# A change to a kernel

A Trainium2 kernel in raw Bass. Each change is traced through the code before it is run; then its result is given, and at the end why.

## The inputs

From the reference program:

~~~python
kernel_name = 'mk_seq_preln_d1_jaxref_r4_332231'
_drawn_inputs = setup_inputs
def setup_inputs(seed: int=0):
    np.random.seed(seed)
    _w = jnp.asarray
    def _L0_attn_setup():
        import jax, jax.numpy as jnp
        import numpy as np
        B, S, QD = (2, 1024, 512)
        H, D = (32, 64)
        INNER = H * D
        key = jax.random.key(seed)
        ks = jax.random.split(key, 6)
        scale = 1.0 / np.sqrt(QD)
        return {'hidden_states': jax.random.normal(ks[0], (B, S, QD), dtype=jnp.float32), 'Wq': jax.random.normal(ks[1], (QD, INNER), dtype=jnp.float32) * scale, 'Wk': jax.random.normal(ks[2], (QD, INNER), dtype=jnp.float32) * scale, 'Wv': jax.random.normal(ks[3], (QD, INNER), dtype=jnp.float32) * scale, 'Wo': jax.random.normal(ks[4], (INNER, QD), dtype=jnp.float32) * (1.0 / np.sqrt(INNER)), 'bo': jax.random.normal(ks[5], (QD,), dtype=jnp.float32) * 0.01}
    _L0_attn_in = _L0_attn_setup()
    def _L0_ffn_setup():
        import jax, jax.numpy as jnp
        import numpy as np
        E, TOP_K, D, H = (8, 2, 512, 352)
        B, S = (2, 512)
        key = jax.random.key(seed)
        ks = jax.random.split(key, 8)
        x = jax.random.normal(ks[0], (B, S, D), dtype=jnp.float32)
        gate_w = jax.random.normal(ks[1], (E, D), dtype=jnp.float32) * (1.0 / np.sqrt(D))
        gate_b = jax.random.normal(ks[2], (E,), dtype=jnp.float32) * 0.01
        bias = jnp.zeros((E,), dtype=jnp.float32)
        w1 = jax.random.normal(ks[3], (E, H, D), dtype=jnp.float32) * (1.0 / np.sqrt(D))
        b1 = jax.random.normal(ks[4], (E, H), dtype=jnp.float32) * 0.01
        w2 = jax.random.normal(ks[5], (E, D, H), dtype=jnp.float32) * (1.0 / np.sqrt(H))
        b2 = jax.random.normal(ks[6], (E, D), dtype=jnp.float32) * 0.01
        return {'x': x, 'gate_w': gate_w, 'gate_b': gate_b, 'bias': bias, 'w1': w1, 'b1': b1, 'w2': w2, 'b2': b2}
    _L0_ffn_in = _L0_ffn_setup()
    _d = {'L0_attn_hidden_states': _L0_attn_in['hidden_states'], 'L0_attn_Wq': _L0_attn_in['Wq'], 'L0_attn_Wk': _L0_attn_in['Wk'], 'L0_attn_Wv': _L0_attn_in['Wv'], 'L0_attn_Wo': _L0_attn_in['Wo'], 'L0_attn_bo': _L0_attn_in['bo'], 'L0_ffn_gate_w': _L0_ffn_in['gate_w'], 'L0_ffn_gate_b': _L0_ffn_in['gate_b'], 'L0_ffn_bias': _L0_ffn_in['bias'], 'L0_ffn_w1': _L0_ffn_in['w1'], 'L0_ffn_b1': _L0_ffn_in['b1'], 'L0_ffn_w2': _L0_ffn_in['w2'], 'L0_ffn_b2': _L0_ffn_in['b2']}
    _x0 = _d['L0_attn_hidden_states']
    _d['L0_attn_hidden_states'] = jax.random.normal(jax.random.fold_in(jax.random.key(seed), 1), (1, 2048, 512), dtype=_x0.dtype)
    del _x0
    return _d
def setup_inputs(seed=0):
    import zlib
    import numpy as np
    out = dict(_drawn_inputs(seed))
    spreads = {'L0_ffn_bias': (0.0, 0.1)}
    factors = {'L0_ffn_b1': 8.0, 'L0_ffn_b2': 8.0}
    for name, (base, spread) in spreads.items():
        noise = np.random.default_rng([zlib.crc32(name.encode()), seed]).standard_normal(out[name].shape)
        drawn = base * np.exp(spread * noise) if base else spread * noise
        out[name] = jnp.asarray(drawn.astype(out[name].dtype))
    for name, factor in factors.items():
        out[name] = (out[name] * factor).astype(out[name].dtype)
    return out
~~~

## The kernel

This version passes the check below. Parts that the changes do not touch are left out, as marked.

~~~python
from contextlib import ExitStack
import concourse.bass as bass
from concourse import mybir
F32 = mybir.dt.float32
F32R = mybir.dt.float32r
BF16 = mybir.dt.bfloat16
F16 = mybir.dt.float16
I32 = mybir.dt.int32
U32 = mybir.dt.uint32
ALU = mybir.AluOpType
ACT = mybir.ActivationFunctionType
AX_X = mybir.AxisListType.X
ds = bass.ds
P = 128
T = 2048
D = 512
INNER = 2048
# ... lines 18 to 20 left out
CW = 512
NC = INNER // CW
# ... lines 23 to 39 left out
def block_kernel(nc, x, Wq, Wk, Wv, Wo, bo, gate_w, gate_b, gbias, w1, b1, w2, b2, out):
# ... lines 41 to 51 left out
    xnT_hi = sb("xnT_hi", 2 * D, 128 * KB, F32R)
    xnT_lo = sb("xnT_lo", 2 * D, 132 * KB, F32R)
# ... lines 54 to 75 left out
    wq_hi = [sb(f"wq_hi{c}", FB * CW, WQ_HI[c] * KB, F32R) for c in range(NC)]
    wq_lo = [sb(f"wq_lo{c}", FB * CW, WQ_LO[c] * KB, F32R) for c in range(NC)]
# ... lines 78 to 82 left out
    x_in = sb("x_in", D, 170 * KB)
# ... lines 84 to 87 left out
    gw_b = sb("gw_b", 5 * D, 180 * KB)
    gw_late = sb("gw_late", 3 * D, 190 * KB)
# ... lines 90 to 148 left out
    before = small_sb("before", P, BF16)
# ... lines 150 to 179 left out
    with ExitStack() as ctx:
# ... lines 181 to 186 left out
        pT = pb("pT", 1)
# ... lines 188 to 191 left out
        s_gw = sem("s_gw")
# ... lines 193 to 197 left out
        s_wq = [sem(f"s_wq{i}") for i in range(NC)]
# ... lines 199 to 216 left out
        xnT_put = sem("xnT_put")
        xnT_ready = sem("xnT_ready")
        xnT_hi_ready = sem("xnT_hi_ready")
        xnT_lo_ready = sem("xnT_lo_ready")
# ... lines 221 to 245 left out
        wq_lo_ready = sem("wq_lo_ready")
# ... lines 247 to 254 left out
        s_xin = sem("s_xin")
        xb_ready = sem("xb_ready")
# ... lines 257 to 271 left out
        s_w1a = sem("s_w1a")
# ... lines 273 to 343 left out
        gw_bank = (pA[:, 0:512], pA[:, 512:1024], gw_late[:, 2 * D:3 * D])
# ... lines 345 to 347 left out
        def _(sp):
# ... lines 349 to 351 left out
            for g in range(4):
# ... lines 353 to 357 left out
                if g == 0:
                    sp.dma_start(b1_in[:, :], b1).then_inc(s_b, 16)
                    sp.dma_start(b2_in[:, :], b2.rearrange("e (f n) -> (e f) n", n=P)).then_inc(s_b, 16)
                    sp.dma_start(gw_in[:, :], gate_w).then_inc(s_b, 16)
            sp.dma_start(bo_b[:, :], bo.partition_broadcast(P)).then_inc(s_small, 16)
            sp.dma_start(gb_b[:, :], gate_b.partition_broadcast(P)).then_inc(s_small, 16)
            sp.dma_start(gb2_b[:, :], gbias.partition_broadcast(P)).then_inc(s_small, 16)
            for c in range(1, NC):
# ... lines 366 to 370 left out
            def load_pair(n, b):
                sp.dma_start(wv_in[:, b * D:(b + 1) * D].rearrange("p (f n) -> p f n", f=FB),
                             Wv[:, ds(n * P, P)].rearrange("(f p) n -> p f n", p=P)).then_inc(s_wv[b], 16)
                sp.dma_start(wo_in[:, b * D:(b + 1) * D], Wo[ds(n * P, P), :]).then_inc(s_wv[b], 16)
            load_pair(0, 0)
            load_pair(1, 1)
            sp.wait_ge(wk_lo_ready, NC * FB)
            load_wq(0)
            sp.wait_ge(xnT_ready, NT)
            for g in range(4):
                sp.dma_start(xnT_dram[4 * g:4 * g + 4].rearrange("t p n -> p t n"),
                             xnT[:, 4 * g * D:4 * (g + 1) * D].rearrange("p (t n) -> p t n", t=4)
                             ).then_inc(xnT_stored, 16)
            with sp.Fori(1, NP // 2 - 2) as h:
                for b in range(2):
                    sp.wait_ge(m_put, 2 * h + (b - 1))
                    load_pair(2 * h + b, b)
            def last_pair(n):
                sp.wait_ge(m_put, n - 1)
                load_pair(n, n % 2)
            def next_wq(c):
                sp.wait_ge(wq_hi_ready, 2 * c)
                sp.wait_ge(wq_lo_ready, 2 * c)
                load_wq(c)
            last_pair(NP - 4)
            next_wq(1)
            next_wq(2)
            last_pair(NP - 3)
            last_pair(NP - 2)
            next_wq(3)
            last_pair(NP - 1)
            sp.wait_ge(c_hi_ready, NP)
            sp.wait_ge(c_lo_ready, NP)
            sp.wait_ge(xnT_stored, 64)
            sp.dma_start(xnT_in[:, :], xnT_dram[2]).then_inc(s_xnTin, 16)
            sp.dma_start(x_in[:, :], x[0:P, :]).then_inc(s_xin, 16)
            sp.wait_ge(m_put, NP)
            sp.wait_ge(m_lo_ready, NP)
            sp.wait_ge(meta_src_ready, 1)
            sp.dma_start(meta_rows[0:P, :], meta_src[:, :]).then_inc(meta_filled, 16)
            sp.dma_start(meta_rows[P:MROWS, :], meta_src[0:MROWS - P, :]).then_inc(meta_filled, 16)
            sp.wait_ge(zero_ready, 1)
            sp.dma_start(out[T:T + P, :], zero[:, :]).then_inc(dump_stored, 16)
            sp.dma_start(xn2_dram[T:T + P, :], zero[:, :]).then_inc(dump_stored, 16)
# ... lines 415 to 432 stand in the diff
                sp.dma_start(x_in[:, :], x[ds((t + 1) * P, P), :]).then_inc(s_xin, 16)
                sp.wait_ge(xn2_ready, t)
# ... lines 435 to 440 stand in the diff
                tile_io(t)
            tile_io(NT - 2)
            def load_w2(e):
                sp.dma_start(w2_in[e][:, :].rearrange("p (f n) -> p f n", f=FB)[:, :, 0:H],
                             w2[e].rearrange("(f p) n -> p f n", p=P)).then_inc(s_w2[e], 16)
            sp.wait_ge(q_put, NC * NT - 3)
            load_w1(6, 10, s_w1b)
            sp.wait_ge(q_put, NC * NT - 2)
            load_w1(10, 14, s_w1b)
            sp.wait_ge(x2_ready, NT - 1)
            sp.dma_start(out[(NT - 2) * P:(NT - 1) * P, :], x2[:, :]).then_inc(x2_stored, 16)
            sp.wait_ge(xn2_ready, NT - 1)
            sp.dma_start(xn2_dram[(NT - 2) * P:(NT - 1) * P, :], xn2[:, :]).then_inc(xn2_stored, 16)
            sp.wait_ge(q_put, NC * NT - 1)
            load_w1(14, 15, s_w1b)
            sp.wait_ge(q_put, NC * NT)
            load_w1(15, 16, s_w1c)
            load_w2(0)
            load_w2(1)
            sp.wait_ge(dots_done, E * (NT - 2))
            load_w1(17, W1T, s_w1c)
            sp.wait_ge(o_put, NC * NT)
            load_w1(16, 17, s_w1c)
            sp.wait_ge(x2_ready, NT)
            sp.dma_start(out[(NT - 1) * P:NT * P, :], x2[:, :]).then_inc(x2_stored, 16)
            sp.wait_ge(xn2_ready, NT)
            sp.dma_start(xn2_dram[(NT - 1) * P:NT * P, :], xn2[:, :]).then_inc(xn2_stored, 16)
            sp.wait_ge(w_sub_put, 4)
            sp.wait_ge(xn2T_put, 2)
            sp.wait_ge(x2_stored, 16 * NT)
            sp.wait_ge(xn2_stored, 16 * NT)
            for e in range(2, 6):
                load_w2(e)
            sp.wait_ge(w_put, W1T)
            sp.wait_ge(w_sub_put, W1_SUBS)
            for e in range(6, E):
                load_w2(e)
            sp.wait_ge(s_add[0], 16 * (NS // 2 + 1))
            sp.wait_ge(s_add[1], 16 * (NS // 2))
            sp.wait_ge(x2_stored, 16 * NT)
            sp.wait_ge(dump_stored, 32)
        @block.gpsimd
        def _(pool):
            pool.memset(ident[:, :], 1.0).then_inc(pool_own, 1)
# ... lines 485 to 522 left out
            def put_xb(t):
                pool.wait_ge(s_xin, 16 * t + 16)
                if not (isinstance(t, int) and t == 0):
                    pool.wait_ge(x2_ready, t)
                pool.tensor_tensor(xb[:, :], x_in[:, :], bo_b[:, :], ALU.add).then_inc(xb_ready, 1)
# ... lines 528 to 623 left out
            pool.wait_ge(q_put, NC * NT)
# ... lines 625 to 638 left out
            pool.wait_ge(qs_ready, NC * NT)
            pool.wait_ge(o_put, NC * NT)
# ... lines 641 to 683 left out
            gather(1)
            for i in range(2, 5):
                gather(i)
            for i in range(NS):
                if i + 5 < NS:
                    gather(i + 5)
                add_out(i)
        @block.scalar
        def _(act):
            def split_wk(c, b):
                if c == 0:
                    act.wait_ge(s_wk0[b], 16)
                else:
                    act.wait_ge(s_wk, 16 * c)
                at_ = (c * FB + b) * CW
                nc.scalar.copy(wk_hi[:, at_:at_ + CW], wk_in[:, b * CW:(b + 1) * CW]).then_inc(wk_hi_ready, 1)
            def sqrt_var(t):
                act.wait_ge(var_ready, t + 1)
                nc.scalar.activation(rs[:, 0:1], mv[:, 1:2], ACT.Sqrt, bias=eps[:, :]).then_inc(sqrt_ready, 1)
            def put_xnT(t):
                act.wait_ge(xnT_put, t + 1)
                nc.scalar.copy(xnT[:, ds(t * D, D)], pT[:, :]).then_inc(xnT_ready, 1)
            def split_xnT(n, t, b):
                if isinstance(n, int) and n < 2:
                    act.wait_ge(xnT_ready, n + 1)
                else:
                    act.wait_ge(kproj_done, n - 1)
                    act.nop(nofuse=True)
                nc.scalar.copy(xnT_hi[:, b * D:(b + 1) * D], xnT[:, ds(t * D, D)]).then_inc(xnT_hi_ready, 1)
            def split_xn(n, t, b):
                if not (isinstance(n, int) and n < 2):
                    act.wait_ge(a_done, n - 1)
                nc.scalar.copy(xn_hi[:, b * D:(b + 1) * D], xn[:, ds(t * D, D)]).then_inc(xn_hi_ready, 1)
            def split_k(n, b):
                act.wait_ge(kproj_done, n + 1)
                if not (isinstance(n, int) and n < 2):
                    act.wait_ge(a_done, n - 1)
                nc.scalar.activation(k_hi[:, b * CW:(b + 1) * CW], pK[:, b * 512:(b + 1) * 512],
                                     ACT.Relu).then_inc(k_hi_ready, 1)
            def put_at(c):
                act.wait_ge(a_done, c * NT + NT)
                for b in range(2):
                    i = nc.scalar.copy(at[:, b * CW:(b + 1) * CW], pA[:, b * 512:(b + 1) * 512])
                i.then_inc(at_act, 1)
# ... lines 728 to 737 stand in the diff
            split_xn(0, 0, 0)
            split_k(0, 0)
            put_xnT(1)
            split_xnT(1, 1, 1)
            sqrt_var(2)
            act.wait_ge(bT_put, 1)
            nc.scalar.copy(b1T[:, 0:2 * E], pX[:, 32:32 + 2 * E])
            nc.scalar.copy(b1T[0:HR, 2 * E:3 * E], pX[0:HR, 32 + 2 * E:32 + 3 * E])
            nc.scalar.copy(gwT[:, :], pX[:, 96:128])
            nc.scalar.copy(b2T[:, :], pX[:, 64:96]).then_inc(bT_ready, 1)
            for n in range(NT):
                if n > 0:
                    split_k(n, n % 2)
                    act.wait_ge(xn_kept, n + 1)
                    split_xn(n, n, n % 2)
                for c, b in wk_blocks(n):
                    split_wk(c, b)
                if n + 2 < NT:
                    put_xnT(n + 2)
                    act.wait_ge(xnT_ready, n + 3)
                split_xnT(n + 2, (n + 2) % NT, n % 2)
                if n + 3 < NT:
                    sqrt_var(n + 3)
            split_xn(NT, 0, 0)
            put_at(0)
            def act_operands(n, b, loads):
                act.wait_ge(s_wv[b], loads)
                nc.scalar.copy(wv_hi[:, b * D:(b + 1) * D], wv_in[:, b * D:(b + 1) * D])
                nc.scalar.copy(wo_hi[:, b * D:(b + 1) * D], wo_in[:, b * D:(b + 1) * D]).then_inc(operands_hi, 1)
            def act_pair(n, j):
                nc.scalar.copy(blocks(at_hl)[:, :, 0:P], blocks(at)[:, :, j * P:(j + 1) * P])
                nc.scalar.copy(ks_hl[:, 0:P], kacc[:, ds(n * P, P)]).then_inc(c_hi_ready, 1)
            def act_part(n):
                act.wait_ge(kv_put, n + 1)
                nc.scalar.copy(part[:, :].rearrange("p (a n) -> p a n", a=2), halves(pT)[:, :, P:2 * P]).then_inc(part_ready, 1)
            def act_bd(n):
                act.wait_ge(kv_ready, n + 1)
                for h in range(2):
                    s = slice(h * HD, (h + 1) * HD)
                    i = nc.scalar.copy(bd_hi[s, s], kvT[s, s])
                i.then_inc(kv_hi_ready, 1)
            def act_kv(n):
                act_part(n)
                act_bd(n)
            def act_m(n):
                act.wait_ge(m_put, n + 1)
                nc.scalar.copy(m_hi[:, ds(n * D, D)], m_bank(n)).then_inc(m_hi_ready, 1)
# ... lines 785 to 788 left out
            def act_steps(c, j, last):
                for i in range(4):
                    n = c * NT + 4 * j + i
                    split_k(n, i % 2)
                    split_xnT(n + 2, (i - 2 if last and i >= 2 else 4 * j + (i + 2)), i % 2)
                    if not (isinstance(n, int) and n == NC * NT - 1):
                        split_xn(n + 1, (0 if last and i == 3 else 4 * j + (i + 1)), 1 - i % 2)
                    if isinstance(c, int) and (j, i) in WQ_SPLIT:
                        if (j, i) == WQ_SPLIT[0]:
                            act.wait_ge(xnT_stored, 64)
                            act.wait_ge(xn_lo_ready, n - 3)
                            act.wait_ge(xnT_lo_ready, n - 3)
                        half_wq(*divmod(WQ_SPLIT.index((j, i)), 2))
# ... lines 802 to 809 left out
            def half_wq(c, h):
                act.wait_ge(s_wq[c], 16)
                s = slice(h * 2 * CW, (h + 1) * 2 * CW)
                nc.scalar.copy(wq_hi[c][:, s], wk_in[:, s]).then_inc(wq_hi_ready, 1)
            with act.Fori(1, NC - 1) as c:
# ... lines 815 to 818 left out
            at_ready(NC - 1)
            for j in range(4):
                act_steps(NC - 1, j, j == 3)
            act_operands(NP - 4, 0, 32 * (NP // 2 - 2) + 32)
            put_at(NC - 1)
            at_ready(NC)
# ... lines 825 to 827 left out
                    act.wait_ge(qs_ready, m - 1)
                nc.scalar.activation(q[:, b * CW:(b + 1) * CW], pK[:, b * 512:(b + 1) * 512], ACT.Relu).then_inc(q_ready, 1)
            def act_qs(m, b):
                act.wait_ge(nrec_ready, m + 1)
                for h in range(HC):
                    s = slice(b * CW + h * HD, b * CW + (h + 1) * HD)
                    i = nc.scalar.activation(qs[:, s], q[:, s], ACT.Copy, scale=nrec[:, b * HC + h:b * HC + h + 1])
                i.then_inc(qs_ready, 1)
            def act_qsT(m, b):
                act.wait_ge(qsT_put, m + 1)
                if not (isinstance(m, int) and m < 2):
                    act.wait_ge(o_put, m - 1)
                nc.scalar.copy(qsT_hi[:, b * CW:(b + 1) * CW], pA[:, (2 + b) * 512:(3 + b) * 512]).then_inc(qsT_hi_ready, 1)
            def act_qx(t, b):
                act.wait_ge(q_put, 7 if isinstance(t, int) and t == 2 else 4 * t - 4)
                act.wait_ge(s_xnTin, 16 * t - 16)
                nc.scalar.copy(xnT_hi[:, b * D:(b + 1) * D], xnT_in[:, :]).then_inc(xnT_hi_ready, 1)
            def pair_hi(n):
                act_pair(n, n % 4)
            def last_operands(n):
                act_operands(n, n % 2, 32 * (n // 2) + 32)
            def last_bd(n):
                act.wait_ge(m_put, n)
                act_bd(n)
            N = NP - 4
            last_operands(N + 1)
            pair_hi(N)
            act_q(0, 0)
            half_wq(2, 0)
            half_wq(2, 1)
            act_q(1, 1)
            act_qs(0, 0)
            act_part(N)
            pair_hi(N + 1)
            act_q(2, 0)
            act_qs(1, 1)
            last_bd(N)
            act_qsT(0, 0)
            act_qs(2, 0)
            act_qsT(1, 1)
            act_part(N + 1)
            act_m(N)
            pair_hi(N + 2)
            last_bd(N + 1)
# ... lines 872 to 884 stand in the diff
            act_m(N + 2)
            act_part(N + 3)
            act_qs(4, 0)
            last_bd(N + 3)
            act_q(5, 1)
            act_qsT(4, 0)
            act_qs(5, 1)
            act_q(6, 0)
            act_m(N + 3)
            act_qx(2, 0)
            act_qs(6, 0)
            act_qsT(5, 1)
            act_q(7, 1)
            act_qsT(6, 0)
            act_qs(7, 1)
            def put_xn2T(t):
                act.wait_ge(xn2T_put, t + 1)
                act.wait_ge(meta_filled, 32)
                nc.scalar.copy(xn2T[:, :], pT[:, :]).then_inc(xn2T_ready, 1)
            def act_unit(m, c):
                act_q(m, c % 2)
                act_qsT(m - 1, (c - 1) % 2)
                act_qs(m, c % 2)
            act_unit(8, 0)
            act_qx(3, 1)
            act_unit(9, 1)
            sqrt_var(NT)
            act_unit(10, 2)
            put_xn2T(0)
            sqrt_var(NT + 1)
            act_unit(11, 3)
            act_q(12, 0)
            act_qx(4, 0)
            act_qsT(11, 1)
            act_qs(12, 0)
            act_q(13, 1)
            act.wait_ge(s_gw, 32)
            act.wait_ge(x2_ready, 2)
            act.wait_ge(score_ready, 1)
            for n in range(2):
                i = nc.scalar.copy(gw_bank[n], gw_late[:, n * D:(n + 1) * D])
            i.then_inc(gw_put, 1)
            act_qsT(12, 0)
            act_qs(13, 1)
# ... lines 929 to 933 left out
            def act_tile(t, b):
                for c in range(NC):
# ... lines 936 to 949 left out
            def w_hi(k):
                act.wait_ge(w_put, k + 1)
                src, rows, dst = w_step(k, w1_hi, w2_hi, w_bank(k))
                nc.scalar.copy(dst, src).then_inc(w_hi_ready, 1)
            def w_act_lo(k):
                act.wait_ge(w_sub_put, PE_STEPS.index(k) + 1)
                src, rows, dst = w_step(k, w1_lo, w2_lo, w_bank(k))
                nc.scalar.copy(dst, src).then_inc(w_act_ready, 1)
            act.wait_ge(o_put, NC * NT)
# ... lines 959 to 973 left out
            def act_gT(i):
# ... lines 975 to 977 left out
                nc.scalar.copy(gT_hi[:, :], pT[:, :]).then_inc(gT_hi_ready, 1)
            def act_h(i):
# ... lines 980 to 982 left out
                nc.scalar.copy(h_in[:, :], pK[:, 0:H]).then_inc(h_ready, 1)
# ... lines 984 to 1014 left out
        def _(dve):
# ... lines 1016 to 1026 left out
                nc.vector.bn_stats(st6[:, :], src).then_inc(bn_stats_done, 1)
                dve.wait_ge(bn_stats_done, n + 1)
                dve.nop(nofuse=True)
                nc.vector.bn_aggr(mv[:, :], st6[:, :]).then_inc(var_ready, 1)
            def normalize(dst, src):
                return nc.vector.tensor_scalar(dst, src, mv[:, 0:1], rs[:, 4:5], ALU.subtract, ALU.mult)
            def layernorm1(t, b):
                stats(xn[:, ds(t * D, D)], t)
                newton_rstd(t)
                if not (isinstance(t, int) and t < 2):
                    dve.wait_ge(xnT_put, t - 1)
                    dve.wait_ge(xn_kept, t - 1)
                normalize(xn_new[:, b * D:(b + 1) * D], xn[:, ds(t * D, D)]).then_inc(xn_ready, 1)
            def lo(dst, src, hi):
                return nc.vector.tensor_tensor(dst, src, f(hi), ALU.subtract)
            def split_wk(c, b):
                dve.wait_ge(wk_hi_ready, c * FB + b + 1)
                at_ = (c * FB + b) * CW
                lo(wk_lo[:, at_:at_ + CW], wk_in[:, b * CW:(b + 1) * CW], wk_hi[:, at_:at_ + CW]).then_inc(wk_lo_ready, 1)
            def split_xnT(n, t, b):
                dve.wait_ge(xnT_hi_ready, n + 1)
                s = slice(b * D, (b + 1) * D)
                lo(xnT_lo[:, s], xnT[:, ds(t * D, D)], xnT_hi[:, s]).then_inc(xnT_lo_ready, 1)
            def split_xn(n, t, b):
                dve.wait_ge(xn_hi_ready, n + 1)
                s = slice(b * D, (b + 1) * D)
                lo(xn_lo[:, s], xn[:, ds(t * D, D)], xn_hi[:, s]).then_inc(xn_lo_ready, 1)
            def split_k(n, b):
                dve.wait_ge(k_hi_ready, n + 1)
                s = slice(b * CW, (b + 1) * CW)
                nc.vector.scalar_tensor_tensor(out=k_lo[:, s], in0=pK[:, b * 512:(b + 1) * 512], scalar=0.0,
                                               in1=f(k_hi[:, s]), op0=ALU.max, op1=ALU.subtract
                                               ).then_inc(k_lo_ready, 1)
            def add_k(c, n, b):
                if isinstance(n, int) and n == 0:
                    dve.wait_ge(consts_ready, 5)
                else:
                    dve.wait_ge(kacc_done, n)
                acc = kacc[:, ds(c * CW, CW)]
                nc.vector.scalar_tensor_tensor(out=acc, in0=pK[:, b * 512:(b + 1) * 512], scalar=0.0, in1=acc,
                                               op0=ALU.max, op1=ALU.add).then_inc(kacc_done, 1)
            def put_at(c):
                dve.wait_ge(a_done, c * NT + NT)
                for b in range(2, 4):
                    i = nc.vector.tensor_copy(at[:, b * CW:(b + 1) * CW], pA[:, b * 512:(b + 1) * 512])
# ... lines 1072 to 1080 stand in the diff
            split_xn(0, 0, 0)
            split_k(0, 0)
            layernorm1(2, 0)
            split_xnT(1, 1, 1)
            add_k(0, 0, 0)
            for n in range(NT):
                if n > 0:
                    split_k(n, n % 2)
                    split_xn(n, n, n % 2)
                    add_k(0, n, n % 2)
                for c, b in wk_blocks(n):
                    split_wk(c, b)
                split_xnT(n + 2, (n + 2) % NT, n % 2)
                if n + 3 < NT:
                    if n % 4 == 1:
                        dve.wait_ge(s_x[(n + 3) // 4], 64)
                    layernorm1(n + 3, (n + 3) % 2)
            split_xn(NT, 0, 0)
            put_at(0)
            def dve_pair(n, j, b):
                dve.wait_ge(c_hi_ready, n + 1)
                if not (isinstance(n, int) and n >= NP - 4):
                    s = slice(b * D, (b + 1) * D)
                    lo(wv_lo[:, s], wv_in[:, s], wv_hi[:, s])
                    lo(wo_lo[:, s], wo_in[:, s], wo_hi[:, s])
                nc.vector.tensor_tensor(blocks(at_hl)[:, :, P:2 * P], blocks(at)[:, :, j * P:(j + 1) * P],
                                        f(blocks(at_hl)[:, :, 0:P]), ALU.subtract)
                lo(ks_hl[:, P:2 * P], kacc[:, ds(n * P, P)], ks_hl[:, 0:P]).then_inc(c_lo_ready, 1)
            def dve_kvT(n):
                dve.wait_ge(part_ready, n + 1)
                if isinstance(n, int) and n >= NP - 4:
                    dve.wait_ge(kv_lo_ready, n)
                nc.vector.tensor_tensor(ksum[:, ds(n * P, P)], pT[:, 256:256 + P], part[:, P:2 * P], ALU.add)
                nc.vector.tensor_tensor(kvT[:, :], pT[:, 0:P], part[:, 0:P], ALU.add).then_inc(kv_ready, 1)
            def dve_bd(n):
                dve.wait_ge(kv_hi_ready, n + 1)
                for h in range(2):
                    s = slice(h * HD, (h + 1) * HD)
                    i = lo(bd_lo[s, s], kvT[s, s], bd_hi[s, s])
                i.then_inc(kv_lo_ready, 1)
            def dve_kv(n):
                dve_kvT(n)
                dve_bd(n)
            def dve_m(n):
                dve.wait_ge(m_hi_ready, n + 1)
                lo(m_lo[:, ds(n * D, D)], m_bank(n), m_hi[:, ds(n * D, D)]).then_inc(m_lo_ready, 1)
            def half_wq(c, h):
                dve.wait_ge(wq_hi_ready, 2 * c + h + 1)
                s = slice(h * 2 * CW, (h + 1) * 2 * CW)
                lo(wq_lo[c][:, s], wk_in[:, s], wq_hi[c][:, s]).then_inc(wq_lo_ready, 1)
            def dve_chunk(c):
                for j in range(4):
                    for i in range(4):
# ... lines 1134 to 1136 left out
                        split_xnT(n + 2, (4 * j + i + 2) % NT, i % 2)
                        if not (isinstance(n, int) and n == NC * NT - 1):
                            split_xn(n + 1, (4 * j + i + 1) % NT, 1 - i % 2)
                        if isinstance(c, int) and (j, i) in WQ_SPLIT:
                            half_wq(*divmod(WQ_SPLIT.index((j, i)), 2))
# ... lines 1142 to 1149 left out
            with dve.Fori(1, NC - 1) as c:
                dve_chunk(c)
            dve_chunk(NC - 1)
# ... lines 1153 to 1165 left out
            def dve_qsT(m, b):
                dve.wait_ge(qsT_hi_ready, m + 1)
                s = slice(b * CW, (b + 1) * CW)
                lo(qsT_lo[:, s], pA[:, (2 + b) * 512:(3 + b) * 512], qsT_hi[:, s]).then_inc(qsT_lo_ready, 1)
            def dve_qx(t, b):
                dve.wait_ge(xnT_hi_ready, t + (NC * NT + 1))
                s = slice(b * D, (b + 1) * D)
                lo(xnT_lo[:, s], xnT_in[:, :], xnT_hi[:, s]).then_inc(xnT_lo_ready, 1)
            def residual(t):
                dve.wait_ge(o_put, 7 if isinstance(t, int) and t == 0 else 4 * t + 4)
                dve.wait_ge(xb_ready, t + 1)
# ... lines 1177 to 1186 left out
            def dots(t, first, last):
                dve.wait_ge(xn2_ready, t + 1)
                for e in range(first, last):
                    w = gw_b[:, e * D:(e + 1) * D] if e < 5 else gw_bank[e - 5]
                    if isinstance(t, int) and t == 1 and e < 2:
                        dve.wait_ge(xn2T_ready, 1)
                        dve.wait_ge(score_put, 1)
                    else:
                        dve.wait_ge(dots_done, E * t + (e - 1 - E))
                    nc.vector.scalar_tensor_tensor(out=gprod[e % 2][:, :], in0=xn2[:, :], scalar=1.0, in1=w, op0=ALU.mult,
                                                   op1=ALU.mult, accum_out=scores[:, e:e + 1]).then_inc(dots_done, 1)
            def put_scores(t):
                if isinstance(t, int) and t in (0, NT - 1):
                    dve.wait_ge(score_put, 1 if t == 0 else 2)
                    s, dots_of = scores_pe[:, :], pT[:, 0:E]
                else:
                    dve.wait_ge(dots_done, E * t)
                    s = dots_of = scores[:, :]
                nc.vector.tensor_tensor(s, dots_of, gb_b[:, :], ALU.add).then_inc(score_sum, 1)
                dve.wait_ge(score_sum, t + 1)
                nc.vector.tensor_tensor(s, s, gb2_b[:, :], ALU.add).then_inc(score_ready, 1)
                dve.wait_ge(score_ready, t + 1)
                dve.nop(nofuse=True)
                nc.vector.max(top8[:, :], s).then_inc(top_done, 1)
                dve.wait_ge(top_done, t + 1)
                dve.nop(nofuse=True)
                nc.vector.max_index(topi8[:, :], top8[:, :], s).then_inc(topi_done, 1)
                nc.vector.tensor_copy(top[:, ds(t * E, E)], top8[:, :])
                dve.wait_ge(topi_done, t + 1)
                nc.vector.tensor_copy(topi[:, ds(t * E, E)], topi8[:, :]).then_inc(top_kept, 1)
            def pair_lo(n):
                dve_pair(n, n % 4, n % 2)
            N = NP - 4
            pair_lo(N)
            dve_q(0, 0, 0)
            half_wq(2, 0)
            dve_q(1, 1, 1)
            dve_kvT(N)
            pair_lo(N + 1)
            dve_q(2, 0, 0)
            dve_bd(N)
            dve_qsT(0, 0)
            half_wq(2, 1)
            dve_qsT(1, 1)
            dve_kvT(N + 1)
            dve_m(N)
            pair_lo(N + 2)
# ... lines 1234 to 1244 stand in the diff
            dve_kvT(N + 3)
            dve_m(N + 2)
            dve_bd(N + 3)
            dve_q(5, 2, 1)
            dve_qsT(4, 0)
            dve_q(6, 3, 0)
            dve_m(N + 3)
            dve_qx(2, 0)
            dve_qsT(5, 1)
            dve_q(7, 3, 1)
            dve_qsT(6, 0)
            nc.vector.tensor_scalar(neg_ident[:, :], ident[:, :], -1.0, None, ALU.mult).then_inc(neg_ready, 1)
            def put_slot8(r, b):
                dve.wait_ge(rank_put, r + 1)
                dve.wait_ge(r_consts, 1)
                nc.vector.tensor_tensor(slot8[b][:, :], pT[:, 0:E], ebase[:, :], ALU.add).then_inc(slot_ready, 1)
            def x2_stats(t):
                residual(t)
                dve.wait_ge(x2_ready, t + 1)
                stats(x2[:, :], t + NT)
            dve_q(8, 0, 0)
            dve_qsT(7, 1)
            dve_qx(3, 1)
            dve_q(9, 1, 1)
            dve_qsT(8, 0)
            x2_stats(0)
            layernorm2(0)
            dve_q(10, 2, 0)
            dve_qsT(9, 1)
            x2_stats(1)
            dve_q(11, 3, 1)
            dve_qsT(10, 0)
            layernorm2(1)
            dve.wait_ge(s_gw, 32)
            dots(1, 0, 4)
            dve_q(12, 0, 0)
            dve_qsT(11, 1)
            dve_qx(4, 0)
            dve.wait_ge(s_small, 48)
            put_scores(0)
            dve_q(13, 1, 1)
            dve_qsT(12, 0)
            put_slot8(0, 0)
            dve.wait_ge(gw_put, 1)
# ... lines 1289 to 1298 left out
            def dve_tile(t, b):
                for c in range(NC):
# ... lines 1301 to 1334 left out
            def tiles_per_expert():
                c16 = cmp[:, 0:E * NT].rearrange("p (e k) -> p e k", e=E)
                c8 = by8(cmp[:, 0:E * E])
                v.tensor_copy(n_e[:, :], pT[:, E:2 * E]).then_inc(tiles_step, 1)
# ... lines 1339 to 1370 left out
            def dve_gT(i):
                dve.wait_ge(gT_hi_ready, i + 1)
                lo(gT_lo[:, :], pT[:, :], gT_hi[:, :]).then_inc(gT_lo_ready, 1)
            def dve_hT(i, b):
                dve.wait_ge(hT_ready, i + 1)
                if not (isinstance(i, int) and i < 2):
                    dve.wait_ge(y_put, i - 1)
                v.tensor_copy(hT_hi[b][:, :], hT[:, :]).then_inc(hT_hi_ready, 1)
                dve.wait_ge(hT_hi_ready, i + 1)
                lo(hT_lo[b][:, :], hT[:, :], hT_hi[b][:, :]).then_inc(hT_lo_ready, 1)
            def dve_y(i, b, added):
                dve.wait_ge(y_put, i + 1)
                if not (isinstance(i, int) and i < 2):
                    dve.wait_ge(s_add[b], added)
                v.tensor_scalar(y[:, b * D:(b + 1) * D], pK[:, 512:1024], slot_gate[:, ds(i, 1)], None,
                                ALU.mult).then_inc(y_ready, 1)
            dve_gT(0)
            for k in range(WSTEPS - 2, WSTEPS):
                w_lo(k)
            hT_fill()
            dve_gT(1)
            dve_hT(0, 0)
            put_gates()
            dve_gT(2)
            dve_hT(1, 1)
            dve.wait_ge(gates_ready, 1)
            for i in range(2, 4):
                dve_gT(i + 1)
                dve_y(i - 2, i % 2, 0)
                dve_hT(i, i % 2)
            with dve.Fori(2, NS // 2) as h:
                for b in range(2):
                    dve_gT(2 * h + (b + 1))
                    dve_y(2 * h + (b - 2), b, 16 * h - 16)
                    dve_hT(2 * h + b, b)
            dve_y(NS - 3, 0, 16 * (NS // 2) - 16)
            dve_hT(NS - 1, 0)
            dve_y(NS - 2, 1, 16 * (NS // 2) - 16)
            dve_y(NS - 1, 0, 16 * (NS // 2))
        @block.tensor
        def _(pe):
            def three(dst, lhs, rhs, start, stop):
                nc.tensor.matmul(dst, lhs[0], rhs[0], start=start, stop=False)
                nc.tensor.matmul(dst, lhs[0], rhs[1], start=False, stop=False)
                return nc.tensor.matmul(dst, lhs[1], rhs[0], start=False, stop=stop)
            def two(pair, at, n):
                return (pair[0][:, at:at + n] if isinstance(at, int) else pair[0][:, ds(at, n)],
                        pair[1][:, at:at + n] if isinstance(at, int) else pair[1][:, ds(at, n)])
            pe.wait_ge(ident_ready, 1)
            def transpose_xn(t, b):
                pe.wait_ge(xn_ready, t + 1)
                if not (isinstance(t, int) and t == 0):
                    pe.wait_ge(xnT_ready, t)
                for i in range(FB):
                    last = nc.tensor.transpose(pT[:, i * P:(i + 1) * P], xn_new[:, b * D + i * P:b * D + (i + 1) * P], ident[:, :])
                last.then_inc(xnT_put, 1)
            def project_k(n, c, b):
                pe.wait_ge(xnT_lo_ready, n + 1)
                if not (isinstance(n, int) and n < 2):
                    pe.wait_ge(kacc_done, n - 1)
                for i in range(FB):
                    if isinstance(n, int) and n == 0:
                        pe.wait_ge(wk_lo_ready, i + 1)
                    last = three(pK[:, b * 512:(b + 1) * 512], two((xnT_hi, xnT_lo), b * D + i * P, P),
                                 two((wk_hi, wk_lo), c * (FB * CW) + i * CW, CW), i == 0, i == FB - 1)
                last.then_inc(kproj_done, 1)
            def accumulate_at(n, b, start=False, stop=False):
                pe.wait_ge(xn_lo_ready, n + 1)
                pe.wait_ge(k_lo_ready, n + 1)
                for i in range(FB):
                    last = three(pA[:, i * 512:(i + 1) * 512], two((xn_hi, xn_lo), b * D + i * P, P),
                                 two((k_hi, k_lo), b * CW, CW), start, stop)
                last.then_inc(a_done, 1)
            def keep_clock(n):
                for _ in range(n):
                    nc.tensor.transpose(pA[:, 0:P], ident[:, :], ident[:, :])
            keep_clock(24)
            transpose_xn(0, 0)
            keep_clock(12)
            project_k(0, 0, 0)
            transpose_xn(1, 1)
            pe.wait_ge(s_b, 48)
            for b in range(FB):
                nc.tensor.transpose(pX[:, 96 + b * E:96 + (b + 1) * E], gw_in[:, b * P:(b + 1) * P], ident[0:E, 0:E])
            for b in range(HB):
                w = min(P, H - b * P)
                nc.tensor.transpose(pX[0:w, 32 + b * E:32 + (b + 1) * E], b1_in[:, b * P:b * P + w], ident[0:E, 0:E])
            nc.tensor.transpose(pX[:, 64:96], b2_in[:, :], ident[0:32, 0:32]).then_inc(bT_put, 1)
            def chunk0_pair(p):
                for b in range(2):
                    n = 2 * p + b
                    if isinstance(n, int) and n == 0:
                        accumulate_at(0, 0, True, False)
                        transpose_xn(2, 0)
                        project_k(1, 0, 1)
                        continue
                    if not isinstance(n, int) or n < NT - 1:
                        project_k(n + 1, 0, 1 - b)
                    if not isinstance(p, int) or p < 7:
                        transpose_xn(n + 2, b)
# ... lines 1471 to 1475 left out
            def pe_kv(n, b):
# ... lines 1477 to 1480 left out
                for i in range(FB):
                    for w in (wv_hi, wv_lo):
                        nc.tensor.matmul(pT[:, 0:256], w[:, b * D + i * P:b * D + (i + 1) * P], at_hl[:, i * 256:(i + 1) * 256],
                                         start=i == 0 and w is wv_hi, stop=i == FB - 1 and w is wv_lo)
                nc.tensor.matmul(pT[:, 256:512], ones[:, :], ks_hl[:, :], start=True, stop=True).then_inc(kv_put, 1)
# ... lines 1486 to 1508 left out
            with pe.Fori(1, NC - 1) as c:
                pe_chunk(c)
            pe_chunk(NC - 1)
            def project_q(m, t, c, b):
                if c == 0:
                    pe.wait_ge(xnT_lo_ready, t + (NC * NT + 1))
                if isinstance(m, int) and m < 8:
                    pe.wait_ge(wq_lo_ready, 2 * c + 2)
                if isinstance(m, int) and m < 2:
                    pe.wait_ge(kacc_done, NC * NT)
# ... lines 1519 to 1521 left out
                for i in range(FB):
                    last = three(pK[:, bank * 512:(bank + 1) * 512], two((xnT_hi, xnT_lo), b * D + i * P, P),
# ... lines 1524 to 1533 left out
            def times_m(m, c, b, o):
# ... lines 1535 to 1537 left out
                for j in range(CB):
                    last = three(o, two((qsT_hi, qsT_lo), b * CW + j * P, P),
                                 two((m_hi, m_lo), (c * CB + j) * D, D), c == 0 and j == 0, c == NC - 1 and j == CB - 1)
# ... lines 1541 to 1551 left out
            def transpose_xn2(t):
                pe.wait_ge(xn2_ready, t + 1)
                for i in range(FB):
                    last = nc.tensor.transpose(pT[:, i * P:(i + 1) * P], xn2[:, i * P:(i + 1) * P], ident[:, :])
                last.then_inc(xn2T_put, 1)
            def score(n):
                pe.wait_ge(xn2T_ready, n + 1)
                for i in range(FB):
                    last = nc.tensor.matmul(pT[:, 0:E], xn2T[:, i * P:(i + 1) * P], gwT[:, i * E:(i + 1) * E],
# ... lines 1561 to 1607 left out
            def rank(r, b):
# ... lines 1609 to 1613 left out
                nc.tensor.matmul(pT[:, 0:E], before[:, :], mask[b][:, :], start=True, stop=False)
                i = nc.tensor.matmul(pT[:, 0:E], ones_b[:, :], cum[b][:, :], start=False, stop=True)
                if isinstance(r, int) and r == NT - 1:
                    nc.tensor.matmul(pT[:, E:2 * E], ones_b[:, :], mask[b][:, :], start=True, stop=False)
                    i = nc.tensor.matmul(pT[:, E:2 * E], ones_b[:, :], cum[b][:, :], start=False, stop=True)
                i.then_inc(rank_put, 1)
            def pe_tile(t, b):
                for c in range(NC):
# ... lines 1622 to 1629 left out
            for c in range(NC):
# ... lines 1631 to 1654 left out
            def w_transpose(k):
                if k == 0:
                    pe.wait_ge(s_w1a, 16 * 6)
                    pe.wait_ge(q_ready, NC * NT)
# ... lines 1659 to 1716 left out
            def pe_gT(i, b):
# ... lines 1718 to 1720 left out
                for n in range(FB):
                    last = nc.tensor.transpose(pT[:, n * P:(n + 1) * P], xg[:, b * D + n * P:b * D + (n + 1) * P], ident[:, :])
# ... lines 1723 to 1795 left out
~~~

## The check

Each version is built for the chip and then run in the instruction-level simulator with its race detector on. The run must end, and the outputs must be finite and agree with the reference within bounds. A version can fail by a data race, a semaphore race, a deadlock, NaN or inf, wrong values, a read of memory that it has not written, or a refusal by the build. The simulator fills memory that was never written with NaN and refuses most reads of bytes that still belong to an earlier tile.

## Change 1, to the kernel above

~~~diff
--- before.py
+++ after.py
@@ -415,18 +415,20 @@
             def load_w1(first, last, s_w1):
                 for k in range(first, last):
                     sp.dma_start(w1_in[k][:, :], w1_rows[k * P:(k + 1) * P, :]).then_inc(s_w1, 16)
-            gw_rows = gate_w.rearrange("e d -> (e d)")
-            sp.dma_start(gw_late[:, :], gw_rows[5 * D:].partition_broadcast(P)).then_inc(s_gw, 16)
-            sp.dma_start(gw_b[:, :], gw_rows[0:5 * D].partition_broadcast(P)).then_inc(s_gw, 16)
-            sp.wait_ge(wq_lo_ready, 2 * NC)
-            load_w1(0, 4, s_w1a)
-            sp.wait_ge(xb_ready, 1)
-            sp.dma_start(x_in[:, :], x[P:2 * P, :]).then_inc(s_xin, 16)
-            def tile_io(t):
+            def next_xnT(t):
                 sp.wait_ge(xnT_hi_ready, t + (NC * NT + 2))
                 sp.wait_ge(xnT_lo_ready, t + (NC * NT + 2))
                 if not isinstance(t, int) or t + 2 < NT:
                     sp.dma_start(xnT_in[:, :], xnT_dram[ds(t + 2, 1)].rearrange("a p n -> (a p) n")).then_inc(s_xnTin, 16)
+            next_xnT(1)
+            gw_rows = gate_w.rearrange("e d -> (e d)")
+            sp.dma_start(gw_late[:, :], gw_rows[5 * D:].partition_broadcast(P)).then_inc(s_gw, 16)
+            sp.dma_start(gw_b[:, :], gw_rows[0:5 * D].partition_broadcast(P)).then_inc(s_gw, 16)
+            sp.wait_ge(xb_ready, 1)
+            sp.dma_start(x_in[:, :], x[P:2 * P, :]).then_inc(s_xin, 16)
+            def tile_io(t):
+                if not (isinstance(t, int) and t == 1):
+                    next_xnT(t)
                 sp.wait_ge(x2_ready, t)
                 sp.dma_start(out[ds((t - 1) * P, P), :], x2[:, :]).then_inc(x2_stored, 16)
                 sp.wait_ge(xb_ready, t + 1)
@@ -435,6 +437,8 @@
                 sp.dma_start(xn2_dram[ds((t - 1) * P, P), :], xn2[:, :]).then_inc(xn2_stored, 16)
             tile_io(1)
             tile_io(2)
+            sp.wait_ge(wq_lo_ready, 2 * NC)
+            load_w1(0, 4, s_w1a)
             sp.wait_ge(gw_put, 1)
             load_w1(4, 6, s_w1a)
             with sp.Fori(3, NT - 2) as t:
@@ -728,10 +732,11 @@
             act.wait_ge(consts_ready, 1)
             nc.scalar.activation(warm[:, :], eps[:, :], ACT.Sqrt)
             sqrt_var(0)
-            for b in range(3):
-                split_wk(0, b)
+            split_wk(0, 0)
+            split_wk(0, 1)
             put_xnT(0)
             split_xnT(0, 0, 0)
+            split_wk(0, 2)
             split_wk(0, 3)
             sqrt_var(1)
             act.wait_ge(xn_kept, 1)
@@ -872,13 +877,13 @@
             act_q(3, 1)
             last_operands(N + 2)
             act_qsT(2, 0)
-            half_wq(3, 0)
             act_qs(3, 1)
             act_part(N + 2)
             act_m(N + 1)
             pair_hi(N + 3)
             last_bd(N + 2)
             last_operands(N + 3)
+            half_wq(3, 0)
             act_qsT(3, 1)
             half_wq(3, 1)
             act_q(4, 0)
@@ -1072,9 +1077,10 @@
                 i.then_inc(at_dve, 1)
             dve.wait_ge(s_first, 16)
             layernorm1(0, 0)
-            for b in range(3):
-                split_wk(0, b)
+            split_wk(0, 0)
+            split_wk(0, 1)
             split_xnT(0, 0, 0)
+            split_wk(0, 2)
             split_wk(0, 3)
             dve.wait_ge(s_x[0], 48)
             layernorm1(1, 1)
@@ -1234,11 +1240,11 @@
             dve_bd(N + 1)
             dve_q(3, 1, 1)
             dve_qsT(2, 0)
-            half_wq(3, 0)
             dve_kvT(N + 2)
             dve_m(N + 1)
             pair_lo(N + 3)
             dve_bd(N + 2)
+            half_wq(3, 0)
             dve_qsT(3, 1)
             half_wq(3, 1)
             dve_q(4, 2, 0)
~~~

### Trace

1. The diff, in order.
 - SP, first hunk: the `xnT_hi_ready`/`xnT_lo_ready` waits and the `xnT_in` load become `next_xnT(t)`. `next_xnT(1)` runs before the `gw_late`/`gw_b` loads. `load_w1(0, 4, s_w1a)` and its `wq_lo_ready` wait leave this place.
 - SP, second hunk: that wait and that load come after `tile_io(2)`, before `gw_put`.
 - ACT start: `split_wk(0, 2)` moves behind `put_xnT(0)` and `split_xnT(0, 0, 0)`.
 - ACT later: `half_wq(3, 0)` moves behind `last_operands(N + 3)`.
 - DVE start: `split_wk(0, 2)` moves behind `split_xnT(0, 0, 0)`.
 - DVE later: `half_wq(3, 0)` moves behind `dve_bd(N + 2)`.

2. Can `next_xnT(1)` block for ever? It waits for 1 + 64 + 2 = 67 on both semaphores. The projection of K calls `split_xnT` with n = 0..65 (first 0 and 1, then n + 2 up to 65), which gives 66. Number 67 is `act_qx(2, 0)` on ACT and `dve_qx(2, 0)` on DVE. The ACT one waits `q_put` 7 and `s_xnTin` 16; the latter is the load of `xnT_dram[2]`, issued earlier on SP. The DVE one waits `xnT_hi_ready` 2 + 65 = 67. Neither needs `s_gw`, `s_xin` 32 or a `w1` load.

3. What on ACT or DVE precedes those two and depends on SP's delayed DMAs? Among others, the printed steps wait on `s_wq[2]`, `s_wq[3]`, `s_wv`, `kv_put`, `m_put` and `q_put`. `s_gw` first appears on DVE before `dots(1, 0, 4)`, and on ACT before the `gw_bank` copies, both after `qx(3)`. For `s_xin` 32 the reader is `put_xb(1)`, which also waits `x2_ready` 1. That comes from `x2_stats(0)`, itself after `dve_qx(3, 1)`, which needs the second `xnT_in` load. So `x_in`'s second load was never needed before it. The pool lines 528 to 623 are left out; nothing printed places an earlier need there. No cycle is visible.

4. Is `xnT_in` overwritten too early, now that the load no longer stands behind SP's own waits for `xb_ready` 1 and `wq_lo_ready` 8? Its readers are `act_qx(2)` and `dve_qx(2)`, whose increments are exactly the 67s awaited. The DRAM source was stored under `xnT_stored` 64, awaited by SP earlier. The buffer was already in use from the first load, so no older tenant remains. `act_qx(3)` waits 16·3 − 16 = 32, reached by one further load; the first 16 was consumed before `xnT_hi_ready` 67, so one load only can meet it.

5. The following trips: `tile_io(1)` skips `next_xnT`, waits `x2_ready` 1 and `xb_ready` 2, then runs its other waits. `tile_io(2)` calls `next_xnT(2)`, waiting 68 from `qx(3)`, and loads `xnT_dram[4]`; `act_qx(4)` waits 48 and gets three loads. In the `Fori` from t = 3, t is no int, so `next_xnT(t)` runs each time; a middle trip t = 8 waits 74 and loads tile 10. At t = NT − 2 = 14, 16 < 16 is false and only the waits run, as before.

6. `gw_late` and `gw_b` go to 190–196 KB and 180–190 KB. They are issued later than before, behind all the earlier waits, so any earlier occupant is at least as finished. A later occupant of this place, `w1_in` 4 and 5 perhaps, is loaded behind `gw_put` 1. Its addresses are not printed. `gw_put` needs `s_gw` 32, `x2_ready` 2 and `score_ready` 1, none of them from `load_w1(0, 4)`.

7. `load_w1(0, 4, s_w1a)`: issued after `wq_lo_ready` 2·4 = 8, which `half_wq(3, 1)` on DVE supplies as increment 8. By then `tile_io(2)` has passed. The sole printed reader wait is `pe.wait_ge(s_w1a, 16 * 6)`, total 4 + 2 loads = 96, met only by all of them. The Trainium skill (DMA: Bandwidth & Descriptors) says only the full count means landed, and 96 is the full count. This closes.

8. Start of ACT and DVE. ACT now runs `wk_hi` 1, 2, then waits `xnT_put` 1, copies, waits `xnT_ready` 1, increments `xnT_hi_ready`, then `wk_hi` 3, 4. DVE waits `wk_hi_ready` 1, 2, `xnT_hi_ready` 1, then 3, 4: the same order, so no cross-wait. `xnT_put` 1 comes from PE after `xn_ready` 1, which needs only `sqrt_var(0)`, issued earlier. PE in `project_k(0, 0, 0)` waits `xnT_lo_ready` 1 and then `wk_lo_ready` i + 1 for each i: chunk 2 waits for 3, delivered by `split_wk(0, 2)`. The order of the wk increments is unchanged (1, 2, 3, 4), so each value still names its chunk. `pT` is overwritten by tile 1 only after `xnT_ready` 1.

9. Does `half_wq(3, 0)` in its later place meet a deadlock? It waits `s_wq[3]` 16. SP issues that in `next_wq(3)` after `m_put` 13 and wq counts 6, which need halves 0..5 only. The steps now placed ahead of it: `act_m(N + 1)` waits `m_put` 14, and `last_operands(N + 3)` waits `s_wv[1]` 256, loaded by SP behind `m_put` 14 and behind `next_wq(3)`. None needs `wq_lo_ready` 7. PE wants 6 for c = 2 and 8 for c = 3. DVE's calls name c = 3 first at m = 6, after both halves on ACT and DVE. In DVE, `half_wq(3, 0)` waits `wq_hi_ready` 7; before it in ACT stand `pair_hi(N + 3)` and `last_bd(N + 2)`, whose DVE partners stand before it as well.

10. Does the move expose `wk_in`? `c_hi_ready`/`c_lo_ready` 16 used to imply that the first half of the last `wk_in` had been read; now they do not, and SP loads `xnT_in` and `x_in` (170–172 KB) behind those counts. Would either lie in the first 4 KB of `wk_in`? The second half was read after those counts already. Its address is left out. The printed guard `wq_lo_ready` 8 stands exactly in front of four `w1_in` tiles, 4·2 KB = 8 KB, the size of `wk_in` (4·512·4 B), which suggests that these are its successors and not `x_in`. Nothing printed shows an overlap; some doubt stays. `wq_hi[3]` and `wq_lo[3]` are written later, which only helps against older tenants.

11. Forecast. The riskiest new access is the early `xnT_in` reload, closed by the 67 on both semaphores; the next is the later reading of `wk_in`'s first half, where the layout is left out. Every wait has a producer that precedes it without a cycle, and values are unchanged. A pass is expected; a failure, if any, would be a data race on `wk_in`.

Verdict before the run: it passes the check (chance of passing: 87 in 100).

### Result

The version passed the check. It also gave the right result on a Trainium2 chip.

## Why change 1 passed

A near version failed with a data race:

~~~text
PsumBankConflict: PSUM bank conflict (core 0): DVE READ(pT) and the earlier Activation READ(pT) both use PSUM bank 6, partitions 0-31, and nothing orders them: the earlier instruction is Activation instruction #6 and engine DVE is only synchronized with Activation instructions through #5.
Prior Instruction I-1710 : ACT TensorCopy wait:S[xnT_put]>=1 out=[dt.float32@xnT_52_set:[[8192, 128], [1, 512]]] in=[dt.float32@pT_set:[[512, 128], [1, 512]]]  update:S[xnT_ready]++1
[cut]
~~~

From that version to this one:

~~~diff
--- before.py
+++ after.py
@@ -735,7 +735,6 @@
             split_wk(0, 0)
             split_wk(0, 1)
-            act.wait_ge(xnT_put, 1)
-            nc.scalar.copy(xnT_hi[:, 0:D], pT[:, :]).then_inc(xnT_hi_ready, 1)
             put_xnT(0)
+            split_xnT(0, 0, 0)
             split_wk(0, 2)
             split_wk(0, 3)
@@ -1081,6 +1080,5 @@
             split_wk(0, 0)
             split_wk(0, 1)
-            dve.wait_ge(xnT_hi_ready, 1)
-            lo(xnT_lo[:, 0:D], pT[:, :], xnT_hi[:, 0:D]).then_inc(xnT_lo_ready, 1)
+            split_xnT(0, 0, 0)
             split_wk(0, 2)
             split_wk(0, 3)
@@ -1430,6 +1428,4 @@
                 if not (isinstance(t, int) and t == 0):
                     pe.wait_ge(xnT_ready, t)
-                if isinstance(t, int) and t == 1:
-                    pe.wait_ge(xnT_lo_ready, 1)
                 for i in range(FB):
                     last = nc.tensor.transpose(pT[:, i * P:(i + 1) * P], xn_new[:, b * D + i * P:b * D + (i + 1) * P], ident[:, :])
~~~

The easiest break is the start-up use of `pT` (bank 6). Here ACT alone reads it for tile 0, in `put_xnT(0)`. `split_xnT(0, 0, 0)` waits `xnT_ready` 1 and copies from `xnT` in SBUF. DVE waits `xnT_hi_ready` 1, whose increment follows that copy, and subtracts from `xnT[:, ds(t * D, D)]`. PE overwrites `pT` for tile 1 only after `xnT_ready` 1, so its one reader has finished.

The near version copied `xnT_hi` straight out of `pT`, and DVE's `lo(xnT_lo[:, 0:D], pT[:, :], ...)` waited only for that copy. ACT then issued `put_xnT(0)`, a second read of `pT`: instruction #6, I-1710, while DVE was synchronized through #5. The DVE instruction is cut from the message, but the count names that `lo`: on ACT the warm-up, `sqrt_var(0)`, two `split_wk` and the copy to `xnT_hi` are #1 to #5, and the `xnT_hi_ready` wait in front of `lo` covers just those. Its PE wait on `xnT_lo_ready` 1 guarded the overwrite, not the two readers.

The deciding rule is in the message and in the Trainium skill (PSUM — Partial Sum Buffer): two engines on one bank and quadrant collide, reads against reads included.

The other moves hold too: the `xnT_in` reload waits 67 on both splits, and each `half_wq` wait has an earlier producer.

The trace in hindsight. The forecast was right. Steps 2, 4 and 8 carried most of it: 67 = 1 + 64 + 2 closes the `xnT_in` reload, and `wk_lo_ready` 3 still comes from `split_wk(0, 2)`. Step 8 closed only the overwrite of `pT`; it never asked whether DVE also reads that bank beside `put_xnT(0)`, the risk the near version met. Steps 6 and 10 rested on left-out addresses: "w1_in 4 and 5 perhaps" and the successors of `wk_in` are guesses. Step 3 left pool lines unseen. The result settles the doubts of steps 3 and 10 for this run: no deadlock and no race on `wk_in` was reported, so the passing version does not show that second fault.

To carry over. When a start-up step is rerouted between PSUM and its SBUF copy, list every engine that reads the bank and check that a wait orders each pair, two readers included; a guard on the next overwrite does not do that.
